# A change to a kernel

A Trainium2 kernel in raw Bass. Each change is traced through the code before it is run; then its result is given, and at the end why.

## The inputs

From the reference program:

~~~python
kernel_name = 'mk_xattn_ffn_d2_seqx_r4_f1dec4'
~~~

The reference program's inputs, by name, type and shape:

~~~text
x: float32 [4, 512, 512]
ctx_1024: float32 [4, 512, 256]
L0_xattn_Wq: float32 [128, 256]
L0_xattn_bq: float32 [128]
L0_xattn_Wk: float32 [128, 256]
L0_xattn_bk: float32 [128]
L0_ffn_gate_cp: float32 [8134]
L0_ffn_up_cp: float32 [8134]
L0_ffn_down_cp: float32 [8134]
L1_xattn_in_proj_w: float32 [512, 256]
L1_xattn_conv_w: float32 [512, 1, 4]
L1_xattn_conv_b: float32 [512]
L1_xattn_x_proj_w: float32 [48, 512]
L1_xattn_dt_proj_w: float32 [512, 16]
L1_xattn_dt_proj_b: float32 [512]
L1_xattn_A_log: float32 [512, 16]
L1_xattn_D: float32 [512]
L1_ffn_gate_kernel: float32 [512, 32]
L1_ffn_gate_proj: float32 [32, 512, 192]
L1_ffn_up_proj: float32 [32, 512, 192]
L1_ffn_down_proj: float32 [32, 192, 512]
~~~

## The kernel

This version passes the check below. Parts that the changes do not touch are left out, as marked.

~~~python
from contextlib import ExitStack
import numpy as np
import concourse.bass as bass
from concourse import mybir
ds = bass.ds
F32 = mybir.dt.float32
F32R = mybir.dt.float32r
U8, I32, U32 = mybir.dt.uint8, mybir.dt.int32, mybir.dt.uint32
ALU = mybir.AluOpType
ACT = mybir.ActivationFunctionType
AX = mybir.AxisListType.X
P = 128
NB, L, D = 4, 512, 512
DC = 256
KC = D // P
LT = L // P
NT = NB * LT
DK = 128
DI, NS, R, TAPS = 512, 16, 16, 4
INTER = 2048
NE, M, TOPK = 32, 192, 8
EPS = 1e-5
NCTRL = max(16, int(INTER * D / 128.9))
GW = 2 * P
NG = INTER // GW
IPAD = INTER + L
ROW = D + NE + 1
REGION = NB * L + P
UNROLL = 8
NTILE = -(-(NB * L * TOPK // P + NE - 1) // UNROLL) * UNROLL
NMETA = NTILE + UNROLL
NSLOT, NRAW = 4, 2
SPLIT_AHEAD, LOAD_AHEAD = 2, 3
FIELDS = 11
BASE, EXPERT, SLOT, FIRST, LOADS, SPLITS, LOAD_RAW, SPLIT_RAW, SPLIT_SLOT, GO, RLOADS = range(FIELDS)
def spline_constants():
    n = INTER * D
    t = np.linspace(0.0, NCTRL - 1.0, n, dtype=np.float64)
    i = np.clip(np.floor(t).astype(np.int64), 0, NCTRL - 2)
    t0, ia = t[::P], i[::P]
    ib = np.minimum(ia + 1, NCTRL - 2)
    r = (NCTRL - 1.0) / (n - 1)
    cubic = 0.5 * np.array([[0, -1, 2, -1], [2, 0, -5, 3], [0, 1, 4, -3], [0, 0, -1, 1]], np.float64)
    table = np.zeros((KC, 2, 4, 4, IPAD))
    taps = np.full((KC, 2, 4, IPAD), -1, np.int64)
    for ab, ix in enumerate((ia, ib)):
        f = (t0 - ix).reshape(INTER, KC).T
        for j in range(4):
# ... lines 49 to 53 left out
            taps[:, ab, j, :INTER] = np.clip(ix + j - 1, 0, NCTRL - 1).reshape(INTER, KC).T
    powers = np.zeros((KC, 2, 4, 4, KC, 2, P))
    y = np.arange(P) * r
# ... lines 57 to 60 left out
    second = (i.reshape(-1, P) != ia[:, None]).T.astype(np.uint8)
    by_gate = second.reshape(P, NG, GW, KC).transpose(1, 0, 3, 2).reshape(NG, P, KC * GW)
    by_down = second.reshape(P, D, NG, 2).transpose(2, 0, 3, 1).reshape(NG, P, 2 * D)
    masks = np.zeros((NG + 2, P, KC * GW + 2 * D), np.uint8)
    masks[:NG] = np.concatenate([by_gate, by_down], 2)
    return (table.reshape(P, IPAD).astype(np.float32), taps, powers.reshape(P, KC * 2 * P).astype(np.float32), masks)
def build(nc, a):
# ... lines 68 to 73 left out
    with ctx:
        X = ctx.enter_context(nc.sbuf_tensor("X", [P, NT, D], F32))
        ident = ctx.enter_context(nc.sbuf_tensor("ident", [P, P], F32))
        negA = ctx.enter_context(nc.sbuf_tensor("negA", [P, KC, NS], F32))
        bank = [ctx.enter_context(nc.psum_tensor(f"bank{i}", [P, 512], F32)) for i in range(8)]
        block_a(nc, a, X, ident, negA, bank, dt_d, dtu_d, du_d, bc_d)
        with ExitStack() as s:
            hT = s.enter_context(nc.sbuf_tensor("hT", [P, KC, NB * L], F32))
            Rt = [s.enter_context(nc.sbuf_tensor(f"R{n}", [P, IPAD], F32)) for n in ("gate", "up", "down")]
            powers = s.enter_context(nc.sbuf_tensor("powers", [P, KC, 2, P], F32))
            block_b0(nc, a, X, ident, bank, hT, Rt, powers)
            block_b(nc, a, X, negA, bank, hT, Rt, powers, dt_d, dtu_d, du_d, bc_d, y_d)
        meta = ctx.enter_context(nc.sbuf_tensor("meta", [1, FIELDS, NMETA], I32))
        block_c(nc, a, X, ident, bank, meta, y_d, rows_d)
        block_d(nc, a, ident, bank, meta, rows_d)
def mem(nc, s, block_name):
    def sb(name, shape, dt=F32):
        return s.enter_context(nc.sbuf_tensor(f"{block_name}_{name}", shape, dt))
    def sem(name):
        return s.enter_context(nc.semaphore(f"{block_name}_{name}"))
    return sb, sem
def block_a(nc, a, X, ident, negA, bank, dt_d, dtu_d, du_d, bc_d):
    with ExitStack() as s:
        sb, sem = mem(nc, s, "A")
# ... lines 98 to 106 left out
        xn, XT = sb("xn", [P, LT, D]), sb("XT", [P, KC, L])
# ... lines 108 to 112 left out
        pos, ex, one, ln = (sb(n, [P, KC, L]) for n in ("pos", "ex", "one", "ln"))
        dtv, dtu, du = (sb(n, [P, KC, L]) for n in ("dtv", "dtu", "du"))
        ld_x, ld_w, ld_ctx = sem("ld_x"), sem("ld_w"), sem("ld_ctx")
        qk_ps, qk_sb = sem("qk_ps"), sem("qk_sb")
        in_ps, conv_seed, conv_step, conv_done, u_done = (sem(n) for n in ("in_ps", "conv_seed", "conv_step", "conv_done", "u_done"))
        passed = sem("passed")
        ln_var, ln_root = sem("ln_var"), sem("ln_root")
        ln_step, xn_done, xT_ps, xT_sb = sem("ln_step"), sem("xn_done"), sem("xT_ps"), sem("xT_sb")
        e_ps, row_max, att_exp, att_inv, att_done = (sem(n) for n in ("e_ps", "row_max", "att_exp", "att_inv", "att_done"))
        aT_ps, aT_sb, o_ps, x1_done = sem("aT_ps"), sem("aT_sb"), sem("o_ps"), sem("x1_done")
        xd_ps, xd_sb, dt_ps, dt_abs, dt_pos = (sem(n) for n in ("xd_ps", "xd_sb", "dt_ps", "dt_abs", "dt_pos"))
        sp_exp, sp_one, sp_ln, sp_fix, sp_sum, dt_done = (sem(n) for n in ("sp_exp", "sp_one", "sp_ln", "sp_fix", "sp_sum", "dt_done"))
        dtu_done, du_done, stored, negA_exp, negA_done = (sem(n) for n in ("dtu_done", "du_done", "stored", "negA_exp", "negA_done"))
# ... lines 126 to 128 left out
        def _(sp):
            for dst, name in ((ident[:, :], "ident"), (wqT[:, :, :], "wqT"), (wkT[:, :, :], "wkT"), (bq[:, :], "bq"),
# ... lines 131 to 136 left out
            with sp.Fori(0, NB) as b:
                sp.wait_ge(in_ps, b * 4)
                sp.dma_start(ctxT[:, :, :], a["ctxT"][ds(b, 1)].rearrange("o p c l -> p (o c) l")).then_inc(ld_ctx, 16)
                for wait, dst, src in ((xd_sb, bc_d[ds(b, 1)].rearrange("o n l -> (o n) l"), xdbl[R:R + 2 * NS, :]),
                                       (dt_done, dt_d[ds(b, 1)].rearrange("o k p l -> p (o k) l"), dtv[:, :, :]),
                                       (du_done, du_d[ds(b, 1)].rearrange("o k p l -> p (o k) l"), du[:, :, :]),
                                       (dtu_done, dtu_d[ds(b, 1)].rearrange("o k p l -> p (o k) l"), dtu[:, :, :])):
# ... lines 144 to 147 left out
        def _(pe):
            pe.wait_ge(ld_w, 16 * NW)
            with pe.Fori(0, NB) as b:
                pe.wait_ge(ld_ctx, b * 16 + 16)
                for n, w in enumerate((wqT, wkT)):
                    for c in range(2):
                        mm = pe.matmul(bank[n][:, :], w[:, c, :], ctxT[:, c, :], start=c == 0, stop=c == 1)
                    mm.then_inc(qk_ps, 1)
                for e in range(KC):
                    for c in range(2):
                        mm = pe.matmul(bank[2 + e][:, :], inwT[:, c, e * P:(e + 1) * P], ctxT[:, c, :], start=c == 0, stop=c == 1)
                    mm.then_inc(in_ps, 1)
                pe.wait_ge(xn_done, b * 4 + 4)
                for k in range(KC):
                    if k == 2:
                        pe.wait_ge(qk_sb, b * 2 + 2)
                    for t in range(LT):
                        mm = pe.transpose(bank[(6 + k) % 8][:, t * P:(t + 1) * P], xn[:, t, k * P:(k + 1) * P], ident[:, :])
                    mm.then_inc(xT_ps, 1)
# ... lines 167 to 171 left out
                for k in range(KC):
                    mm = pe.matmul(bank[6][0:R + 2 * NS, :], xpT[:, k, :], u[:, k, :], start=k == 0, stop=k == KC - 1)
                mm.then_inc(xd_ps, 1)
# ... lines 175 to 178 left out
                for k in range(KC):
                    for m in range(4):
                        mm = pe.transpose(bank[2 + k][:, m * P:(m + 1) * P], att[:, m, k * P:(k + 1) * P], ident[:, :])
                    mm.then_inc(aT_ps, 1)
# ... lines 183 to 185 left out
                for t in range(LT):
                    for k in range(KC):
                        mm = pe.matmul(bank[(7, 0, 1, 6)[t]][:, :], XT[:, k, t * P:(t + 1) * P], attT[:, k, :], start=k == 0, stop=k == KC - 1)
                    mm.then_inc(o_ps, 1)
                pe.wait_ge(x1_done, b * 4 + 4)
        @block.scalar
        def _(act):
            act.wait_ge(ld_w, 16 * NW)
            act.activation(alog[:, :, :], alog[:, :, :], ACT.Exp).then_inc(negA_exp, 1)
            with act.Fori(0, NB) as b:
# ... lines 196 to 201 left out
                for e in range(KC):
                    act.wait_ge(in_ps, b * 4 + e + 1)
                    act.activation(conv[:, e, :], bank[2 + e][:, :], ACT.Copy, scale=convw[:, e, TAPS - 1:TAPS]).then_inc(conv_seed, 1)
                for k in range(2):
                    act.wait_ge(xT_ps, b * 4 + k + 1)
                    act.activation(XT[:, k, :], bank[6 + k][:, :], ACT.Copy).then_inc(xT_sb, 1)
# ... lines 208 to 212 left out
                for k in range(2, 4):
                    act.wait_ge(xT_ps, b * 4 + k + 1)
                    act.activation(XT[:, k, :], bank[k - 2][:, :], ACT.Copy).then_inc(xT_sb, 1)
                act.wait_ge(xd_ps, b + 1)
                act.wait_ge(stored, b * 64)
                act.activation(xdbl[:, :], bank[6][0:R + 2 * NS, :], ACT.Copy).then_inc(xd_sb, 1)
# ... lines 219 to 226 left out
                for k in range(2):
                    act.wait_ge(aT_ps, b * 4 + k + 1)
                    act.activation(attT[:, k, :], bank[2 + k][:, :], ACT.Copy).then_inc(aT_sb, 1)
# ... lines 230 to 232 left out
        def _(v):
            v.wait_ge(negA_exp, 1)
            v.tensor_scalar(negA[:, :, :], alog[:, :, :], -1.0, None, ALU.mult).then_inc(negA_done, 1)
            v.wait_ge(ld_x, 16 * NB)
            with v.Fori(0, NB) as b:
                for t in range(LT):
                    i = v.bn_stats(st[:, t, :], X[:, ds(b * LT + t, 1), :])
# ... lines 240 to 250 left out
                for t in range(LT):
                    v.tensor_scalar(xn[:, t, :], X[:, ds(b * LT + t, 1), :].rearrange("p o n -> p (o n)"), mv[:, t, 0:1], rstd[:, t:t + 1],
                                    ALU.subtract, ALU.mult).then_inc(xn_done, 1)
                for e in range(KC):
                    v.wait_ge(conv_seed, b * 4 + e + 1)
                    for j in range(1, TAPS):
                        i = v.scalar_tensor_tensor(out=conv[:, e, j:], in0=bank[2 + e][:, 0:L - j],
                                                   scalar=convw[:, e, TAPS - 1 - j:TAPS - j], in1=conv[:, e, j:],
                                                   op0=ALU.mult, op1=ALU.add)
# ... lines 260 to 269 left out
                for k in range(KC):
                    i = v.tensor_scalar(du[:, k, :], u[:, k, :], Dp[:, k:k + 1], None, ALU.mult)
# ... lines 272 to 275 left out
                for m in range(4):
                    v.tensor_scalar(att[:, m, :], att[:, m, :], rinv[:, m:m + 1], None, ALU.mult).then_inc(att_done, 1)
# ... lines 278 to 285 left out
                v.scalar_tensor_tensor(out=ex[:, :, :], in0=one[:, :, :], scalar=-1.0, in1=ex[:, :, :], op0=ALU.add, op1=ALU.subtract).then_inc(sp_fix, 1)
                v.wait_ge(sp_fix, b + 1)
                v.tensor_tensor(pos[:, :, :], pos[:, :, :], ex[:, :, :], ALU.subtract).then_inc(sp_sum, 1)
# ... lines 289 to 291 left out
                for t in range(LT):
                    v.wait_ge(o_ps, b * 4 + t + 1)
                    v.tensor_tensor(X[:, ds(b * LT + t, 1), :].rearrange("p o n -> p (o n)"), bank[(7, 0, 1, 6)[t]][:, :],
                                    X[:, ds(b * LT + t, 1), :].rearrange("p o n -> p (o n)"), ALU.add).then_inc(x1_done, 1)
        @block.gpsimd
        def _(g):
            with g.Fori(0, NB) as b:
# ... lines 299 to 306 left out
                g.tensor_tensor(dtu[:, :, :], dtv[:, :, :], u[:, :, :], ALU.mult).then_inc(dtu_done, 1)
# ... lines 308 to 323 left out
def ln_tile(v, X, t, mv, rstd, out):
    mean, scale = (c.rearrange("p o -> p o") for c in (mv[:, ds(t, 1), 0], rstd[:, ds(t, 1)]))
    return v.tensor_scalar(out, X[:, ds(t, 1), :].rearrange("p o n -> p (o n)"), mean, scale, ALU.subtract, ALU.mult)
def block_b0(nc, a, X, ident, bank, hT, Rt, powers):
    with ExitStack() as s:
        sb, sem = mem(nc, s, "B0")
        table = sb("table", [P, IPAD])
        st, mv, rstd, xn = sb("st", [P, NT, 6]), sb("mv", [P, NT, 2]), sb("rstd", [P, NT]), sb("xn", [P, 2, D])
        stats, root = sem("stats"), sem("root")
        ld, ln_step, xn_done, tr, hT_done, r_done = (sem(n) for n in ("ld", "ln_step", "xn_done", "tr", "hT_done", "r_done"))
        block = s.enter_context(nc.Block())
        @block.sync
        def _(sp):
            sp.dma_start(table[:, :], a["table"]).then_inc(ld, 16)
            sp.dma_start(powers[:, :, :, :], a["powers"]).then_inc(ld, 16)
            for n, name in enumerate(("gate", "up", "down")):
# ... lines 340 to 342 left out
        def _(g):
            g.wait_ge(ld, 16 * 14)
            for n in range(3):
                g.tensor_tensor(Rt[n][:, :], Rt[n][:, :], table[:, :], ALU.mult).then_inc(r_done, 1)
# ... lines 347 to 355 left out
        def _(pe):
            with pe.Fori(0, NT // 2) as pair:
                for j in range(2):
                    pe.wait_ge(xn_done, pair * 2 + j + 1)
                    pe.wait_ge(hT_done, pair * 2)
                    for k in range(KC):
                        mm = pe.transpose(bank[j][:, k * P:(k + 1) * P], xn[:, j, k * P:(k + 1) * P], ident[:, :])
                    mm.then_inc(tr, 1)
        @block.scalar
        def _(act):
            ln_root(act, rstd, stats, root, 0)
            with act.Fori(0, NT // 2) as pair:
                for j in range(2):
                    act.wait_ge(tr, pair * 2 + j + 1)
                    act.activation(hT[:, :, ds((pair * 2 + j) * P, P)], bank[j][:, :].rearrange("p (k l) -> p k l", k=KC), ACT.Copy).then_inc(hT_done, 1)
def block_b(nc, a, X, negA, bank, hT, Rt, powers, dt_d, dtu_d, du_d, bc_d, y_d):
    with ExitStack() as s:
        sb, sem = mem(nc, s, "B")
# ... lines 374 to 376 left out
        Wd = [sb(f"Wd{i}", [P, 2, D]) for i in range(2)]
        words = [sb(f"masks{i}", [P, GW + D // 2], I32) for i in range(2)]
        msk = [w[:, :].bitcast(U8) for w in words]
        sil = [sb(f"sil{i}", [P, L]) for i in range(2)]
# ... lines 381 to 384 left out
        dA, dBu, S = (sb(n, [P, NR, L]) for n in ("dA", "dBu", "S"))
        prod = sb("prod", [P, NQ, L])
        ld_dt, ld_yac = sem("ld_dt"), sem("ld_yac")
        ld_bc, ld_msk = [sem(f"ld_bc{i}") for i in range(2)], [sem(f"ld_msk{i}") for i in range(2)]
        g_ps, u_ps, sil_done, inter_done, y_ps, add_done = (sem(n) for n in ("g_ps", "u_ps", "sil_done", "inter_done", "y_ps", "add_done"))
        passed = sem("passed")
        w_ps, w_first, w_done = sem("w_ps"), sem("w_first"), sem("w_done")
        dA_done, dBu_done, s_done, prod_done, yac_done, stored = (sem(n) for n in ("dA_done", "dBu_done", "s_done", "prod_done", "yac_done", "stored"))
# ... lines 393 to 395 left out
        def w_unit(unit, buf):
            if unit < 4:
                w = (Wg, Wu)[unit // 2][buf]
                return w[:, 2 * (unit % 2):2 * (unit % 2) + 2, :].rearrange("p c i -> p (c i)")
            return Wd[buf][:, unit - 4, :]
        def unit_order():
            return {(4 * h + 1 + unit // 2, unit % 2): (1 - h, unit) for h in range(2) for unit in range(NU)}
        UNITS = unit_order()
        COUNT = {k: n for n, k in enumerate(sorted(UNITS))}
        @block.sync
        def _(sp):
            sp.dma_start(words[0][:, :], a["masks"][0]).then_inc(ld_msk[0], 16)
            with sp.Fori(0, NB) as b:
                sp.wait_ge(s_done, b * IT)
                sp.dma_start(dtv[:, :, :], dt_d[ds(b, 1)].rearrange("o k p l -> p (o k) l")).then_inc(ld_dt, 16)
                sp.dma_start(dtu[:, :, :], dtu_d[ds(b, 1)].rearrange("o k p l -> p (o k) l")).then_inc(ld_dt, 16)
                for j in range(8):
# ... lines 413 to 416 left out
                    for m, t in ((0, Bb), (NS, Cb)):
                        src = bc_d[ds(b, 1), m + 2 * j:m + 2 * j + 2, :].rearrange("o n l -> o (n l)").broadcast_to([P, 2 * L])
                        sp.dma_start(t[j % 2][:, :, :].rearrange("p n l -> p (n l)"), src).then_inc(ld_bc[j % 2], 16)
                    if j == 0:
                        sp.wait_ge(stored, b * 16)
                        sp.dma_start(yac[:, :, :], du_d[ds(b, 1)].rearrange("o k p l -> p (o k) l")).then_inc(ld_yac, 16)
                        sp.wait_ge(w_done, b * 2 * NU + NU)
                        sp.dma_start(words[1][:, :], a["masks"][ds(b * 2 + 1, 1)].rearrange("o p n -> (o p) n")).then_inc(ld_msk[1], 16)
                    if j == 4:
                        sp.dma_start(words[0][:, :], a["masks"][ds(b * 2 + 2, 1)].rearrange("o p n -> (o p) n")).then_inc(ld_msk[0], 16)
                sp.wait_ge(yac_done, b * IT + IT)
                sp.dma_start(y_d[ds(b, 1)].rearrange("o k p l -> p (o k) l"), yac[:, :, :]).then_inc(stored, 16)
            sp.wait_ge(stored, NB * 16)
        def pe_unit(pe, unit, buf, b, done):
            pe.wait_ge(w_done, done)
            col = b * L + buf * GW if buf else b * L
            for ab, ps in enumerate((WA, WB)):
                if unit < 4:
                    for c in range(2):
                        cc = 2 * (unit % 2) + c
                        mm = pe.matmul(ps[:, c * GW:(c + 1) * GW], powers[:, cc, ab, :], Rt[unit // 2][:, ds(col, GW)], start=True, stop=True)
                else:
                    mm = pe.matmul(ps[:, :], powers[:, 2 * buf + unit - 4, ab, :], Rt[2][:, ds(b, D, 4)], start=True, stop=True)
            mm.then_inc(w_ps, 1)
        def act_unit(act, unit, buf, n):
            act.wait_ge(w_ps, n + 1)
            act.activation(w_unit(unit, buf), WA[:, :], ACT.Copy).then_inc(w_first, 1)
        def dve_unit(v, unit, buf, n, masks):
            v.wait_ge(ld_msk[buf], masks)
            v.wait_ge(w_first, n + 1)
            v.sem_inc(passed)
            m = msk[buf][:, (unit % 2) * 2 * GW:(unit % 2 + 1) * 2 * GW] if unit < 4 else msk[buf][:, 4 * GW + (unit - 4) * D:4 * GW + (unit - 3) * D]
            v.copy_predicated(w_unit(unit, buf), m, WB[:, :]).then_inc(w_done, 1)
        @block.tensor
        def _(pe):
            for unit in range(NU):
                pe_unit(pe, unit, 0, 0, unit)
            with pe.Fori(0, NB) as b:
                def w_slot(j, pos):
                    if (j, pos) in UNITS:
                        buf, unit = UNITS[(j, pos)]
                        n = NU + COUNT[(j, pos)]
                        pe_unit(pe, unit, buf, b if buf else b + 1, b * 2 * NU + n)
                def gate_up(j, ch):
# ... lines 461 to 463 left out
                    for ps, W, done in ((G[ch], Wg[w], g_ps), (U[ch], Wu[w], u_ps)):
                        for k in range(KC):
                            mm = pe.matmul(ps[:, :], W[:, k, ch * P:(ch + 1) * P], hT[:, k, tb * L:(tb + 1) * L], start=k == 0, stop=k == KC - 1)
                        mm.then_inc(done, 1)
                def down(j):
                    w = j // 4
                    pe.wait_ge(inter_done, b * 16 + 2 * j + 2)
                    for t in range(LT):
                        n = 4 * j + t
                        pe.wait_ge(add_done, b * 32 + max(n - 1, 0))
                        for ch in range(2):
                            mm = pe.matmul(Yb[t % 2][:, :], inter[j % 2][:, ch, t * P:(t + 1) * P], Wd[w][:, ch, :], start=ch == 0, stop=ch == 1)
                        mm.then_inc(y_ps, 1)
                for j in range(8):
# ... lines 478 to 482 left out
                    if j:
                        down(j - 1)
                    gate_up(j, 1)
                down(7)
        @block.scalar
        def _(act):
            for unit in range(NU):
                act_unit(act, unit, 0, unit)
            with act.Fori(0, NB) as b:
                def silu(j, ch):
# ... lines 493 to 495 left out
                    act.activation(sil[ch][:, :], G[ch][:, :], ACT.Silu).then_inc(sil_done, 1)
# ... lines 497 to 501 left out
                for j in range(8):
                    for pos in range(2):
                        if (j, pos) in UNITS:
                            buf, unit = UNITS[(j, pos)]
                            act_unit(act, unit, buf, b * 2 * NU + NU + COUNT[(j, pos)])
# ... lines 507 to 510 left out
        def _(v):
            for unit in range(NU):
                dve_unit(v, unit, 0, unit, 16)
            with v.Fori(0, NB) as b:
                def mult(j, ch):
# ... lines 516 to 522 left out
                    v.tensor_tensor(inter[j % 2][:, ch, :], U[ch][:, :], sil[ch][:, :], ALU.mult).then_inc(inter_done, 1)
# ... lines 524 to 527 left out
                def drive(j, i):
# ... lines 529 to 532 left out
                    v.tensor_tensor(dBu[:, n % NR, :], dtu[:, i % 4, :], Bb[j % 2][:, i // 4, :], ALU.mult).then_inc(dBu_done, 1)
                def scan(n):
# ... lines 535 to 537 left out
                    v.tensor_tensor_scan(S[:, n % NR, :], dA[:, n % NR, :], dBu[:, n % NR, :], 0.0, ALU.mult, ALU.add).then_inc(s_done, 1)
                v.wait_ge(ld_dt, b * 32 + 32)
                for j in range(8):
                    for i in range(8):
# ... lines 542 to 544 left out
                        if i == 0 and j:
                            mult(j - 1, 1)
                        if i == 3:
                            mult(j, 0)
                        if i >= 4 and j:
                            add(j - 1, i - 4)
                        if i in (0, 4) and (j, i // 4) in UNITS:
                            buf, unit = UNITS[(j, i // 4)]
                            dve_unit(v, unit, buf, b * 2 * NU + NU + COUNT[(j, i // 4)], b * 16 + (16 if buf else 32))
                scan(IT - 1)
                mult(7, 1)
# ... lines 556 to 558 left out
        def _(g):
            with g.Fori(0, NB) as b:
                def weigh(n):
# ... lines 562 to 566 left out
                    g.tensor_tensor(prod[:, n % NQ, :], S[:, n % NR, :], Cb[j % 2][:, i // 4, :], ALU.mult).then_inc(prod_done, 1)
# ... lines 568 to 578 left out
def block_c(nc, a, X, ident, bank, meta, y_d, rows_d):
    with ExitStack() as s:
        sb, sem = mem(nc, s, "C")
# ... lines 582 to 584 left out
        z, yg = sb("z", [P, LT, D]), sb("yg", [P, LT, L])
        gk, hT = sb("gk", [P, KC, NE]), sb("hT", [P, LT, D])
        row = [sb(f"row{i}", [P, LT, ROW]) for i in range(2)]
        tok = sb("tok", [P, NT], I32)
        before, ones = sb("before", [P, P]), sb("ones", [P, P])
# ... lines 590 to 601 left out
        stats, root, ln_step, ln_var, ln_rooted = sem("stats"), sem("root"), sem("ln_step"), sem("ln_var"), sem("ln_rooted")
        ld_y, ld_c = [sem(f"ld_y{i}") for i in range(2)], sem("ld_c")
        z_in, z_done, g_done, yT_ps, x2_done, h_in, h_ps, h_sb, lg_ps = (sem(n) for n in ("z_in", "z_done", "g_done", "yT_ps", "x2_done", "h_in", "h_ps", "h_sb", "lg_ps"))
        passed = sem("passed")
        r_step, r_in, r_exp, chosen_done, rank_ps, where_done, scattered, fill_done = (
            sem(n) for n in ("r_step", "r_in", "r_exp", "chosen_done", "rank_ps", "where_done", "scattered", "fill_done"))
        fT_ps, need_done, ends_ps, past_done, meta_ps, m_step, padrow_done, stored = (
            sem(n) for n in ("fT_ps", "need_done", "ends_ps", "past_done", "meta_ps", "m_step", "padrow_done", "stored"))
# ... lines 610 to 616 left out
        def _(sp):
# ... lines 618 to 623 left out
            sp.dma_start(out[NT * P:NT * P + P, :], pad[:, 0:D]).then_inc(stored, 16)
# ... lines 625 to 631 left out
            for e in range(NE):
                first = sp.value_load(padrow[0:1, e:e + 1], min_val=e * REGION, max_val=(e + 1) * REGION - P)
                sp.dma_start(rows_d[ds(first, P), :], pad[:, :]).then_inc(stored, 16)
# ... lines 635 to 647 left out
        def _(v):
            ln_statistics(v, X, st, mv, rstd, stats, root, 0)
            v.wait_ge(ld_c, 16 * len(consts))
            def one(t):
                return t[:, :].rearrange("p (t o) -> p t o", o=1).broadcast_to([P, LT, NE])
            def batch(base, h):
# ... lines 654 to 663 left out
                v.tensor_tensor(yg[:, :, :], y[h][:, :, :], z[:, :, :], ALU.mult).then_inc(g_done, 1)
                for t in range(LT):
                    v.wait_ge(yT_ps, base * 4 + t + 1)
                    x = X[:, ds(base * LT + t, 1), :].rearrange("p o n -> p (o n)")
# ... lines 668 to 670 left out
                for t in range(LT):
                    i = v.bn_stats(st2[:, t, :], X[:, ds(base * LT + t, 1), :])
# ... lines 673 to 684 left out
                for t in range(LT):
                    v.tensor_scalar(row[h][:, t, 0:D], X[:, ds(base * LT + t, 1), :].rearrange("p o n -> p (o n)"), mv2[:, t, 0:1],
                                    rstd2[:, t:t + 1], ALU.subtract, ALU.mult).then_inc(h_in, 1)
                v.tensor_copy(row[h][:, :, ROW - 1:ROW].bitcast(I32), tok[:, ds(base * LT, LT)].rearrange("p (t o) -> p t o", o=1))
# ... lines 689 to 691 left out
                v.tensor_tensor(lg[:, :, :], logits, one(mx), ALU.subtract).then_inc(r_in, 1)
# ... lines 693 to 695 left out
                step(v.tensor_tensor(pr[:, :, :], ex[:, :, :], one(inv), ALU.mult), 4)
# ... lines 697 to 704 left out
                step(v.tensor_tensor(rest[:, :, :], chosen[:, :, :], pr[:, :, :], ALU.mult), 8)
                step(v.tensor_reduce(tsum[:, :], rest[:, :, :], AX, ALU.add), 9)
                step(v.reciprocal(tinv[:, :], tsum[:, :]), 10)
                step(v.tensor_tensor(row[h][:, :, D:D + NE], rest[:, :, :], one(tinv), ALU.mult), 11)
                v.wait_ge(rank_ps, base + 1)
                ranks = bank[1][:, 0:LT * NE].rearrange("p (t e) -> p t e", t=LT)
                step(v.tensor_tensor(place[:, :, :], ranks, fill[:, :].rearrange("p (o e) -> p o e", o=1).broadcast_to([P, LT, NE]), ALU.add), 12)
                step(v.tensor_tensor(place[:, :, :], place[:, :, :], chosen[:, :, :], ALU.mult), 13)
# ... lines 713 to 737 left out
            step(v.tensor_tensor(dd[:, :], tau0[:, :], sc[:, :], ALU.subtract))
            step(v.tensor_scalar(f0[:, :], dd[:, :], float(P), None, ALU.mult))
            step(v.scalar_tensor_tensor(out=f1[:, :], in0=ev[:, :], scalar=float(REGION), in1=f0[:, :], op0=ALU.mult, op1=ALU.add))
# ... lines 741 to 745 left out
            for f, ahead in ((LOADS, LOAD_AHEAD), (SPLITS, SPLIT_AHEAD)):
                step(v.scalar_tensor_tensor(out=meta[:, f, :], in0=ev[:, :], scalar=float(NE - 1 - ahead), in1=f0[:, :], op0=ALU.is_le, op1=ALU.mult))
            for f, ahead, size in ((SLOT, 0, NSLOT), (LOAD_RAW, LOAD_AHEAD, NRAW), (SPLIT_RAW, SPLIT_AHEAD, NRAW), (SPLIT_SLOT, SPLIT_AHEAD, NSLOT)):
                step(v.tensor_scalar(i0[:, :], ev[:, :], float(ahead), None, ALU.add))
                step(v.tensor_scalar(meta[:, f, :], i0[:, :], size - 1, None, ALU.bitwise_and))
            step(v.tensor_scalar(i0[:, :], sc[:, :], UNROLL - 1.0, None, ALU.add))
# ... lines 752 to 754 left out
        def _(act):
            ln_root(act, rstd, stats, root, 0)
            with act.Fori(0, NB) as b:
                act.wait_ge(z_in, b + 1)
                act.activation(z[:, :, :], z[:, :, :], ACT.Silu).then_inc(z_done, 1)
                act.wait_ge(ln_var, b + 1)
                act.activation(rstd2[:, :], rstd2[:, :], ACT.Sqrt).then_inc(ln_rooted, 1)
                for t in range(LT):
                    act.wait_ge(h_ps, b * 4 + t + 1)
                    act.activation(hT[:, t, :], bank[4 + t][:, :], ACT.Copy).then_inc(h_sb, 1)
                act.wait_ge(r_in, b + 1)
                act.activation(ex[:, :, :], lg[:, :, :], ACT.Exp).then_inc(r_exp, 1)
        @block.tensor
        def _(pe):
            pe.wait_ge(ld_c, 16 * len(consts))
            with pe.Fori(0, NB // 2) as pair:
                for h in range(2):
                    b = pair * 2 + h
                    pe.wait_ge(g_done, b + 1)
                    for t in range(LT):
                        for k in range(KC):
                            mm = pe.transpose(bank[t][:, k * P:(k + 1) * P], yg[:, k, t * P:(t + 1) * P], ident[:, :])
                        mm.then_inc(yT_ps, 1)
                    for t in range(LT):
                        pe.wait_ge(h_in, b * 4 + t + 1)
                        for k in range(KC):
                            mm = pe.transpose(bank[4 + t][:, k * P:(k + 1) * P], row[h][:, t, k * P:(k + 1) * P], ident[:, :])
                        mm.then_inc(h_ps, 1)
                    for t in range(LT):
                        pe.wait_ge(h_sb, b * 4 + t + 1)
                        for k in range(KC):
                            mm = pe.matmul(bank[0][:, t * NE:(t + 1) * NE], hT[:, t, k * P:(k + 1) * P], gk[:, k, :], start=k == 0, stop=k == KC - 1)
                    mm.then_inc(lg_ps, 1)
                    pe.wait_ge(chosen_done, b + 1)
                    for t in range(LT):
                        for q in range(t):
                            pe.matmul(bank[1][:, t * NE:(t + 1) * NE], ones[:, :], chosen[:, q, :], start=q == 0, stop=False)
                        pe.matmul(bank[1][:, t * NE:(t + 1) * NE], before[:, :], chosen[:, t, :], start=t == 0, stop=True)
                    for t in range(LT):
                        mm = pe.matmul(bank[2][:, 0:NE], ones[:, :], chosen[:, t, :], start=t == 0, stop=t == LT - 1)
                    mm.then_inc(rank_ps, 1)
                    pe.wait_ge(fill_done, b + 1)
            pe.transpose(bank[3][0:NE, 0:P], fill[:, :], ident[:, :]).then_inc(fT_ps, 1)
            pe.wait_ge(need_done, 1)
            pe.matmul(bank[4][0:NE, 0:1], incl[:, :], need[:, :], start=True, stop=True).then_inc(ends_ps, 1)
            pe.wait_ge(past_done, 1)
            pe.matmul(bank[5][0:1, 0:NMETA], ones[0:NE, 0:1], past[:, :], start=True, stop=True)
            pe.matmul(bank[6][0:1, 0:NMETA], need[:, :], past[:, :], start=True, stop=True).then_inc(meta_ps, 1)
# ... lines 803 to 823 stand in the diff
        def field(eng, f, tile, hi):
            return eng.value_load(meta[0:1, f, ds(tile, 1)], min_val=0, max_val=hi)
        def slot(t, i):
            return t[:, ds(i, 1), :].rearrange("p o n -> p (o n)")
        @block.sync
        def _(sp):
            def load_w(e, i):
                sp.dma_start(slot(raw_gu, i), a["wgu"][ds(e, 1)].rearrange("o p n -> p (o n)")).then_inc(ld_w, 16)
                sp.dma_start(slot(raw_d, i), a["wd"][ds(e, 1)].rearrange("o p n -> p (o n)")).then_inc(ld_w, 16)
            load_w(0, 0)
            for i in range(UNROLL):
                first = field(sp, BASE, i, NE * REGION)
                sp.dma_start(rows[i][:, :], rows_d[ds(first, P), :]).then_inc(ld_rows[i], 16)
            sp.wait_ge(ld_w, 32)
            load_w(1, 1)
            sp.wait_ge(ld_w, 64)
            sp.wait_ge(w_split, 1)
            load_w(2, 0)
            with sp.Fori(0, NTILE // UNROLL) as q:
                with sp.If(field(sp, GO, q * UNROLL, 1) > 0):
                    for i in range(UNROLL):
                        t = q * UNROLL + i
                        with sp.If(field(sp, LOADS, t, 1) > 0):
                            e, buf = field(sp, EXPERT, t, NE - 1 - LOAD_AHEAD), field(sp, LOAD_RAW, t, NRAW - 1)
                            sp.wait_ge(ld_w, (e + LOAD_AHEAD) * 32)
                            sp.sem_inc(passed)
                            sp.wait_ge(w_split, e + (LOAD_AHEAD - NRAW + 1))
                            sp.sem_inc(passed)
                            load_w(e + LOAD_AHEAD, buf)
                        first = field(sp, BASE, t + UNROLL, NE * REGION)
                        sp.wait_ge(added[i % 4], 32 * q + 16 * (i // 4 + 2))
                        sp.sem_inc(passed)
                        sp.dma_start(rows[i][:, :], rows_d[ds(first, P), :]).then_inc(ld_rows[i], 16)
            count = field(sp, RLOADS, NMETA - 1, 16 * (NTILE // UNROLL + 1))
            for i in range(UNROLL):
                sp.wait_ge(ld_rows[i], count)
                sp.sem_inc(passed)
            sp.wait_ge(ld_w, 32 * NE)
        @block.tensor
        def _(pe):
            def turn_rows(i):
                for k in range(KC):
                    mm = pe.transpose(pT[:, k * P:(k + 1) * P], rows[i][:, k * P:(k + 1) * P], ident[:, :])
                mm.then_inc(xT_ps, 1)
            def split_products(ps, hi, lo, whi, wlo, n, last):
                pe.matmul(ps, hi, whi, start=n == 0, stop=False)
                pe.matmul(ps, hi, wlo, start=False, stop=False)
                return pe.matmul(ps, lo, whi, start=False, stop=last)
            def gate_up(buf, i):
                for k in range(KC):
                    x, w = slice(k * P, (k + 1) * P), slice(k * GUW, (k + 1) * GUW)
                    whi, wlo = (t[:, ds(buf, 1), w].rearrange("p o n -> p (o n)") for t in (gu_hi, gu_lo))
                    mm = split_products(pgu[i % 2][:, 0:GUW], xT_hi[i % 2][:, x], xT_lo[i % 2][:, x], whi, wlo, k, k == KC - 1)
                mm.then_inc(gu_ps, 1)
            pe.wait_ge(ld_rows[0], 16)
            turn_rows(0)
            buf = field(pe, SLOT, 0, NSLOT - 1)
            pe.wait_ge(w_split, 1)
            pe.wait_ge(xT_sb, 1)
            gate_up(buf, 0)
            pe.wait_ge(ld_rows[1], 16)
            turn_rows(1)
            with pe.Fori(0, NTILE // UNROLL) as q:
                with pe.If(field(pe, GO, q * UNROLL, 1) > 0):
                    for i in range(UNROLL):
                        t = q * UNROLL + i
# ... lines 890 to 897 stand in the diff
                        gate_up(next_buf, i + 1)
                        j = (i + 2) % UNROLL
# ... lines 900 to 909 stand in the diff
            def turn(n, i):
                act.wait_ge(xT_ps, n + 1)
                act.activation(xT_hi[i % 2][:, :], pT[:, :], ACT.Copy).then_inc(xT_first, 1)
            def silu(n, i):
                act.wait_ge(gu_ps, n + 1)
# ... lines 915 to 921 stand in the diff
                if e == 0:
                    turn(0, 0)
            silu(0, 0)
            turn(1, 1)
            with act.Fori(0, NTILE // UNROLL) as q:
                with act.If(field(act, GO, q * UNROLL, 1) > 0):
                    for i in range(UNROLL):
                        t = q * UNROLL + i
                        silu(t + 1, i + 1)
                        turn(t + 2, i + 2)
                        with act.If(field(act, SPLITS, t, 1) > 0):
                            e = field(act, EXPERT, t, NE - 1 - SPLIT_AHEAD)
                            raw, buf = field(act, SPLIT_RAW, t, NRAW - 1), field(act, SPLIT_SLOT, t, NSLOT - 1)
                            act.wait_ge(ld_w, (e + SPLIT_AHEAD + 1) * 32)
                            act.sem_inc(passed)
                            split_hi(raw, buf)
        @block.vector
        def _(v):
# ... lines 940 to 950 stand in the diff
            with v.Fori(0, NTILE // UNROLL) as q:
                with v.If(field(v, GO, q * UNROLL, 1) > 0):
# ... lines 953 to 961 stand in the diff
                        v.tensor_copy(ysb[i][:, :], py[i % 2][:, :]).then_inc(y_sb, 1)
        @block.gpsimd
        def _(g):
            def split_lo(raw, buf):
                g.tensor_tensor(slot(gu_lo, buf), slot(raw_gu, raw), slot(gu_hi, buf), ALU.subtract)
# ... lines 967 to 972 stand in the diff
            with g.Fori(0, NTILE // UNROLL) as q:
                with g.If(field(g, GO, q * UNROLL, 1) > 0):
                    for i in range(UNROLL):
                        t = q * UNROLL + i
                        done = 32 * q + 16 * (i // 4 + 1)
                        with g.If(field(g, FIRST, t, 1) > 0):
                            for j in range(4):
                                g.wait_ge(added[j], done + (16 if j < i % 4 else 0))
                            g.sem_inc(passed)
                        g.wait_ge(added[i % 4], done)
                        g.wait_ge(y_sb, t + 1)
                        g.sem_inc(passed)
                        g.indirect_dma_start(a["out"], bass.IndirectOffsetOnAxis(ap=rows[i][:, ROW - 1:ROW].bitcast(U32), axis=0),
                                             ysb[i][:, :], None, compute_op=ALU.add).then_inc(added[i % 4], 16)
                        with g.If(field(g, SPLITS, t, 1) > 0):
                            e = field(g, EXPERT, t, NE - 1 - SPLIT_AHEAD)
                            raw, buf = field(g, SPLIT_RAW, t, NRAW - 1), field(g, SPLIT_SLOT, t, NSLOT - 1)
                            g.wait_ge(w_hi, e + (SPLIT_AHEAD + 1))
                            g.sem_inc(passed)
                            split_lo(raw, buf)
def kernel(**inputs):
    import concourse.bacc as bacc
    from concourse.bass_utils import run_bass_kernel_spmd as run
    x = {k: np.ascontiguousarray(v) for k, v in inputs.items()}
    table, taps, powers, masks = spline_constants()
    def chunked(w):
        return w.reshape(-1, P, w.shape[-1]).transpose(1, 0, 2)
    def windows(cp):
# ... lines 1001 to 1007 stand in the diff
        "x": x["x"],
        "ctxT": x["ctx_1024"].transpose(0, 2, 1).reshape(NB, 2, P, L).transpose(0, 2, 1, 3),
        "wqT": chunked(x["L0_xattn_Wq"].T), "wkT": chunked(x["L0_xattn_Wk"].T),
        "bq": x["L0_xattn_bq"].reshape(P, 1), "bk": x["L0_xattn_bk"].reshape(P, 1),
        "inwT": chunked(x["L1_xattn_in_proj_w"].T),
        "convw": x["L1_xattn_conv_w"].reshape(KC, P, TAPS).transpose(1, 0, 2),
        "convb": x["L1_xattn_conv_b"].reshape(KC, P).T,
        "xpT": chunked(x["L1_xattn_x_proj_w"].T), "dpT": x["L1_xattn_dt_proj_w"].T,
        "dpb": x["L1_xattn_dt_proj_b"].reshape(KC, P).T, "Dp": x["L1_xattn_D"].reshape(KC, P).T,
        "alog": chunked(x["L1_xattn_A_log"]),
        "taps_gate": windows(x["L0_ffn_gate_cp"]), "taps_up": windows(x["L0_ffn_up_cp"]),
        "taps_down": windows(x["L0_ffn_down_cp"]),
        "gk": chunked(x["L1_ffn_gate_kernel"]),
        "wgu": gu, "wd": down,
        "tok": np.arange(NB * L, dtype=np.int32).reshape(NT, P).T,
        "before": np.triu(np.ones((P, P), np.float32), 1), "ones": np.ones((P, P), np.float32),
        "fill": np.tile(region, (P, 1)), "neg_base": -region[:, None], "incl": np.triu(np.ones((NE, NE), np.float32)),
        "pad": np.zeros((P, ROW - 1), np.float32), "pad_tok": NB * L + np.arange(P, dtype=np.int32)[:, None],
        "tau": np.tile(tiles, (NE, 1)), "tau0": tiles[None],
        "ident": np.eye(P, dtype=np.float32), "table": table, "powers": powers.reshape(P, KC, 2, P), "masks": masks.view(np.int32),
    }
    nc = bacc.Bacc("TRN2", target_bir_lowering=False, num_devices=1)
    a, sent = {}, {}
    for name, v in arrays.items():
        sent[f"in_{name}"] = np.ascontiguousarray(v)
        a[name] = nc.dram_tensor(f"in_{name}", v.shape, mybir.dt.from_np(v.dtype), kind="ExternalInput").ap()
    a["out"] = nc.dram_tensor("out_x", (NB * L + P, D), F32, kind="ExternalOutput").ap()
    build(nc, a)
    return run(nc, [sent], core_ids=[0]).results[0]["out_x"][:NB * L].reshape(NB, L, D)
~~~

## The check

Each version is built for the chip and then run in the instruction-level simulator with its race detector on. The run must end, and the outputs must be finite and agree with the reference within bounds. A version can fail by a data race, a semaphore race, a deadlock, NaN or inf, wrong values, a read of memory that it has not written, or a refusal by the build. The simulator fills memory that was never written with NaN and refuses most reads of bytes that still belong to an earlier tile. The race detector takes semaphore waits and drains, with what follows from them, as order. Queue order serves between TensorE's matmuls and transposes, except in the row-tile case below; on another engine it does not order a compute instruction's write after an earlier compute instruction's read, whatever the distance. It also counts as data races, when nothing orders them, two engines on one PSUM bank and 32-partition quadrant, reads included; two matmuls from different row tiles of one tiling mode into one bank and quadrant; and two Pool instructions in which different Q7 cores both read or both write the same 16 partitions, the cores being counted from each operand's start partition. A wait on an engine's compute instruction covers its earlier compute instructions. Most reads of SBUF or PSUM bytes last written under another tensor's name are refused, padding included.

## Change 1, to the kernel above

~~~diff
--- before.py
+++ after.py
@@ -803,21 +803,21 @@
 def block_d(nc, a, ident, bank, meta, rows_d):
     with ExitStack() as s:
         sb, sem = mem(nc, s, "D")
-        GUW, MH = 2 * M, M // 2
-        raw_gu, raw_d = sb("raw_gu", [P, NRAW, KC * GUW]), sb("raw_d", [MH, NRAW, 2 * D])
+        GUW = 2 * M
+        raw_gu, raw_d = sb("raw_gu", [P, NRAW, KC * GUW]), sb("raw_d", [P, NRAW, 2 * D])
         gu_hi, gu_lo = (sb(f"gu_{h}", [P, NSLOT, KC * GUW], F32R) for h in ("hi", "lo"))
-        d_hi, d_lo = (sb(f"d_{h}", [MH, NSLOT, 2 * D], F32R) for h in ("hi", "lo"))
+        d_hi, d_lo = (sb(f"d_{h}", [P, NSLOT, 2 * D], F32R) for h in ("hi", "lo"))
         rows = [sb(f"rows{i}", [P, ROW]) for i in range(UNROLL)]
         xT_hi, xT_lo = ([sb(f"xT_{h}{i}", [P, KC * P], F32R) for i in range(2)] for h in ("hi", "lo"))
-        sil, inner = [sb(f"sil{i}", [P, M]) for i in range(2)], [sb(f"inner{i}", [P, M]) for i in range(2)]
-        iT_hi, iT_lo = ([sb(f"iT_{h}{i}", [MH, 2 * P], F32R) for i in range(2)] for h in ("hi", "lo"))
+        sil, inner = [sb(f"sil{i}", [P, M]) for i in range(2)], [sb(f"inner{i}", [P, 2 * P]) for i in range(2)]
+        iT_hi, iT_lo = ([sb(f"iT_{h}{i}", [P, 2 * P], F32R) for i in range(2)] for h in ("hi", "lo"))
         ysb = [sb(f"y{i}", [P, D]) for i in range(UNROLL)]
         first_counts = sb("first_counts", [1, 4])
         pT, piT, pgu, py = bank[0], bank[1], [bank[2], bank[3]], [bank[4], bank[5]]
         ld_rows, ld_w = [sem(f"ld_rows{i}") for i in range(UNROLL)], sem("ld_w")
         added = [sem(f"added{i}") for i in range(4)]
         passed = sem("passed")
-        w_hi, w_split = sem("w_hi"), sem("w_split")
+        w_hi, w_split, zeroed = sem("w_hi"), sem("w_split"), sem("zeroed")
         xT_ps, xT_first, xT_sb, gu_ps, sil_done, inner_done, iT_ps, iT_first, iT_sb, y_ps, y_sb = (
             sem(n) for n in ("xT_ps", "xT_first", "xT_sb", "gu_ps", "sil_done", "inner_done", "iT_ps", "iT_first", "iT_sb", "y_ps", "y_sb"))
         block = s.enter_context(nc.Block())
@@ -890,8 +890,8 @@
                         buf, next_buf = field(pe, SLOT, t, NSLOT - 1), field(pe, SLOT, t + 1, NSLOT - 1)
                         next_expert = field(pe, EXPERT, t + 1, NE - 1)
                         pe.wait_ge(inner_done, t + 1)
-                        for c in range(2):
-                            mm = pe.transpose(piT[0:MH, c * P:(c + 1) * P], inner[i % 2][:, c * MH:(c + 1) * MH], ident[:, :])
+                        pe.transpose(piT[:, 0:P], inner[i % 2][:, 0:P], ident[:, :])
+                        mm = pe.transpose(piT[:, P:2 * P], inner[i % 2][:, P:2 * P], ident[:, :])
                         mm.then_inc(iT_ps, 1)
                         pe.wait_ge(xT_sb, t + 2)
                         pe.wait_ge(w_split, next_expert + 1)
@@ -900,10 +900,14 @@
                         pe.wait_ge(ld_rows[j], q * 16 + (16 if i + 2 < UNROLL else 32))
                         turn_rows(j)
                         pe.wait_ge(iT_sb, t + 1)
-                        for c in range(2):
-                            x, w = slice(c * P, (c + 1) * P), slice(c * D, (c + 1) * D)
-                            whi, wlo = (m[:, ds(buf, 1), w].rearrange("p o n -> p (o n)") for m in (d_hi, d_lo))
-                            mm = split_products(py[i % 2][:, :], iT_hi[i % 2][:, x], iT_lo[i % 2][:, x], whi, wlo, c, c == 1)
+                        hi_a = d_hi[:, ds(buf, 1), 0:D].rearrange("p o n -> p (o n)")
+                        lo_a, hi_b = (d_lo[:, ds(buf, 1), c * D:(c + 1) * D].rearrange("p o n -> p (o n)") for c in range(2))
+                        ps = py[i % 2][:, :]
+                        pe.matmul(ps, iT_hi[i % 2][:, 0:P], hi_a, start=True, stop=False)
+                        pe.matmul(ps, iT_hi[i % 2][:, 0:P], lo_a, start=False, stop=False)
+                        pe.matmul(ps, iT_hi[i % 2][:, P:2 * P], hi_b, start=False, stop=False)
+                        pe.matmul(ps, iT_lo[i % 2][:, 0:P], hi_a, start=False, stop=False)
+                        mm = pe.matmul(ps, iT_lo[i % 2][:, P:2 * P], hi_b, start=False, stop=True)
                         mm.then_inc(y_ps, 1)
         @block.scalar
         def _(act):
@@ -915,7 +919,9 @@
                 act.activation(sil[i % 2][:, :], pgu[i % 2][:, 0:M], ACT.Silu).then_inc(sil_done, 1)
             def split_hi(raw, buf):
                 act.activation(slot(gu_hi, buf), slot(raw_gu, raw), ACT.Copy)
-                act.activation(slot(d_hi, buf), slot(raw_d, raw), ACT.Copy).then_inc(w_hi, 1)
+                act.activation(d_hi[:, ds(buf, 1), 0:D].rearrange("p o n -> p (o n)"), raw_d[:, ds(raw, 1), 0:D].rearrange("p o n -> p (o n)"), ACT.Copy)
+                act.activation(d_hi[P // 2:P, ds(buf, 1), D:2 * D].rearrange("p o n -> p (o n)"),
+                               raw_d[P // 2:P, ds(raw, 1), D:2 * D].rearrange("p o n -> p (o n)"), ACT.Copy).then_inc(w_hi, 1)
             for e in range(SPLIT_AHEAD):
                 act.wait_ge(ld_w, 32 * e + 32)
                 split_hi(e, e)
@@ -940,11 +946,17 @@
             def weigh(tile, i):
                 col = field(v, EXPERT, tile, NE - 1)
                 v.wait_ge(sil_done, tile + 1)
-                v.scalar_tensor_tensor(out=inner[i % 2][:, :], in0=sil[i % 2][:, :], scalar=rows[i % UNROLL][:, ds(col + D, 1)],
-                                       in1=pgu[i % 2][:, M:2 * M], op0=ALU.mult, op1=ALU.mult).then_inc(inner_done, 1)
+                weight = rows[i % UNROLL][:, ds(col + D, 1)]
+                def twice(t):
+                    return t.rearrange("p (o n) -> p o n", o=1).broadcast_to([P, 2, M - P])
+                v.scalar_tensor_tensor(out=inner[i % 2][:, P:2 * P].rearrange("p (o n) -> p o n", o=2), in0=twice(sil[i % 2][:, P:M]), scalar=weight,
+                                       in1=twice(pgu[i % 2][:, M + P:2 * M]), op0=ALU.mult, op1=ALU.mult)
+                v.scalar_tensor_tensor(out=inner[i % 2][:, 0:P], in0=sil[i % 2][:, 0:P], scalar=weight,
+                                       in1=pgu[i % 2][:, M:M + P], op0=ALU.mult, op1=ALU.mult).then_inc(inner_done, 1)
             def turn_lo(tile, i):
                 v.wait_ge(xT_first, tile + 1)
                 v.tensor_tensor(xT_lo[i % 2][:, :], pT[:, :], xT_hi[i % 2][:, :], ALU.subtract).then_inc(xT_sb, 1)
+            v.memset(d_hi[0:P // 2, :, D:2 * D].bitcast(F32), 0.0).then_inc(zeroed, 1)
             turn_lo(0, 0)
             weigh(0, 0)
             turn_lo(1, 1)
@@ -953,9 +965,9 @@
                     for i in range(UNROLL):
                         t = q * UNROLL + i
                         v.wait_ge(iT_ps, t + 1)
-                        v.tensor_copy(iT_hi[i % 2][:, :], piT[0:MH, 0:2 * P]).then_inc(iT_first, 1)
+                        v.tensor_copy(iT_hi[i % 2][:, :], piT[:, 0:2 * P]).then_inc(iT_first, 1)
                         v.wait_ge(iT_first, t + 1)
-                        v.tensor_tensor(iT_lo[i % 2][:, :], piT[0:MH, 0:2 * P], iT_hi[i % 2][:, :], ALU.subtract).then_inc(iT_sb, 1)
+                        v.tensor_tensor(iT_lo[i % 2][:, :], piT[:, 0:2 * P], iT_hi[i % 2][:, :], ALU.subtract).then_inc(iT_sb, 1)
                         weigh(t + 1, i + 1)
                         turn_lo(t + 2, i + 2)
                         v.wait_ge(y_ps, t + 1)
@@ -967,6 +979,7 @@
                 g.tensor_tensor(slot(d_lo, buf), slot(raw_d, raw), slot(d_hi, buf), ALU.subtract).then_inc(w_split, 1)
             for e in range(SPLIT_AHEAD):
                 g.wait_ge(w_hi, e + 1)
+                g.wait_ge(zeroed, 1)
                 split_lo(e, e)
             for j in range(4):
                 g.dma_start(first_counts[0:1, j:j + 1], a["tau0"][0:1, j:j + 1]).then_inc(added[j], 16)
@@ -1001,7 +1014,8 @@
         return np.where(taps >= 0, cp[np.maximum(taps, 0)], np.float32(0)).reshape(KC * 2 * 4, IPAD)
     gu = np.concatenate([x["L1_ffn_gate_proj"], x["L1_ffn_up_proj"]], 2)
     gu = gu.reshape(NE, KC, P, 2 * M).transpose(0, 2, 1, 3).reshape(NE, P, KC * 2 * M)
-    down = x["L1_ffn_down_proj"].reshape(NE, 2, M // 2, D).transpose(0, 2, 1, 3).reshape(NE, M // 2, 2 * D)
+    down = x["L1_ffn_down_proj"]
+    down = np.concatenate([down[:, :P], np.concatenate([down[:, P:], down[:, P:]], 1)], 2)
     tiles = np.arange(NMETA, dtype=np.float32)
     region = np.arange(NE, dtype=np.float32) * REGION + 1
     arrays = {
~~~

### Trace

**Step 1. Inventory.**
- Allocations: `raw_d`, `d_hi`, `d_lo` go from 96 to 128 partitions. `inner` goes to `[P, 2*P]` and `iT_hi/lo` to 128 partitions.
- Semaphores: `zeroed` is new.
- PE turn: two transposes of 128 columns fill `piT[:, 0:256]` (bank 1).
- PE down product: six matmuls become five into `py[i % 2]` (banks 4, 5). `hi_a` comes from `d_hi`; `lo_a` and `hi_b` come from `d_lo`.
- ACT `split_hi`: the `d_hi` copy becomes two, the second on partitions 64–127 of columns D:2D.
- DVE `weigh`: two instructions, the first with a step-0 repeat. A `memset` of `d_hi[0:64, :, D:2*D]` increments `zeroed`.
- DVE `iT_hi/lo`: full 128 partitions.
- Pool: `g.wait_ge(zeroed, 1)` before `split_lo` in the prologue.
- Host: `down` becomes `[NE, 128, 1024]`, with rows 128–191 given twice.

**Step 2. Host layout and load.** `down[:, :P]` is [32,128,512]. The inner `concatenate(..., 1)` of two [32,64,512] pieces is [32,128,512], and joining on axis 2 gives [32,128,1024]. `slot(raw_d, i)` is [128,1024], so the DMA shapes match. On partition p, columns D:2D hold row 128 + (p mod 64).

**Step 3. Is `hi_b`, taken from `d_lo`, a wrong operand?** The generator runs c = 0, 1 over `d_lo`, so `hi_b = d_lo[:, buf, D:2D]`. Pool writes `d_lo = raw_d - d_hi`. On partitions 0–63 of the second half `d_hi` is zero, so `d_lo` is w rounded to the F32R output, which is the high part. On partitions 64–127 `d_hi` is the rounded w, so `d_lo` is the low part. One matmul against `hi_b` therefore gives x·w_hi + x·w_lo, provided both halves of the stationary operand carry the same x. The name misleads; the content is what the sum needs.

**Step 4. Does `inner` carry x twice?** M - P = 64. `twice(sil[:, P:M])` is [P,2,64] with step 0. The output `inner[:, P:2P]` is split with o=2, n=64, so columns 128–191 and 192–255 both receive inner 128–191. `pgu[..., M + P:2 * M]` is columns 320–383, the up projection's 128–191. The other instruction covers columns 0–127, with pgu 192–319. After the transpose, `piT[p, P:2P]` is inner[128 + p mod 64], which matches step 2's rows.

**Step 5. The product summed by hand.** The terms are x_hi·a_hi, x_hi·a_lo, x_hi·(b_hi + b_lo), x_lo·a_hi and x_lo·(b_hi + b_lo). That is the earlier three-term product, plus lo·lo on the second chunk. The first matmul has `start=True`, the next three `start=False`, and the last `stop=True`; all cover 128 partitions × 512 columns of one bank. `first_mm` clears the bank's bits once and the others add. No value shifts beyond rounding.

**Step 6. Who writes `d_hi[0:64, slot, D:2D]` before Pool reads it?** `v.memset(d_hi[0:P // 2, :, D:2 * D].bitcast(F32), 0.0)` covers all four slots. Pool reads slots 0 and 1 after `g.wait_ge(zeroed, 1)`. Slots 2 and 3 come later on the same Pool queue, past that satisfied wait. No later writer touches these bytes: ACT writes `[:, buf, 0:D]` and `[64:128, buf, D:2D]`. A second pass over slot 0 (expert 4) still finds zeros. The bitcast keeps the tensor name, so ownership holds.

**Step 7. Does the memset race with ACT?** Both start at the head of the block. The memset covers partitions 0–63, columns 512–1023 of each slot; ACT's first copy covers columns 0–511 and its second covers partitions 64–127. The bytes are disjoint, though the patterns interleave along the row. With accesses compared by their bytes, nothing overlaps.

**Step 8. `w_hi` with three ACT instructions.** Only the last increments. Pool's wait on it covers the two earlier copies by the stated rule. For e=0 Pool waits for 1 and for e=1 it waits for 2; in the loop it waits for `e + 3`, so the counts are unchanged. SP's reload of `raw_d` waits on `w_split`, incremented by Pool's `d_lo` subtract, which itself follows ACT's reads through `w_hi`.

**Step 9. `inner_done` with two DVE writes.** Only the second write increments, once per tile, so `pe.wait_ge(inner_done, t + 1)` keeps its count and covers the first write. At t=0 `inner[0]` is ready after the prologue `weigh(0, 0)`. In trip t, `weigh(t + 1)` rewrites `inner[(t+1) % 2]`, last read by transpose t-1. DVE has by then passed `v.wait_ge(iT_ps, t + 1)`, which covers it. At t=7 of a group, `i + 1` is 8: buffer 0, row 8 % 8 = 0. PSUM `pgu` is released through the same increment, after both reads.

**Step 10. `piT`.** PE rewrites bank 1 at tile t after `inner_done >= t + 1`, and `weigh(t)` follows the `iT_lo` subtract of tile t-1 on DVE. The widened read of partitions 96–127 is covered by the same chain, and both transposes write all 128 partitions, so DVE reads no unwritten PSUM. `iT_hi/lo[i % 2]` is rewritten after `iT_ps >= t + 1`; PE's queue holds the matmuls of tile t-2 before that, so the completion covers them.

**Step 11. Slot reuse.** ACT's split for e+2 in trip t follows `gu_ps >= t + 2`. PE's down matmuls of tile t-1 lie before that `gate_up`, so the old slot's readers are finished. The new matmuls stand in the same place.

**Step 12. Legality.** `scalar_tensor_tensor` has one PSUM tensor input, an SBUF `[P, 1]` scalar, and two free dims. The Trainium skill's PSUM page limits a VectorE instruction to one PSUM tensor input, which is met; all SBUF inputs start at partition 0. ACT at start partition 64 with 64 partitions is an ordinary quadrant start. Pool touches only SBUF, from partition 0. Is the F32 memset into an F32R tensor a refusal? The matmuls read only `d_hi[..., 0:D]`, which ACT writes as F32R; the zeroed bytes feed only Pool. The Trainium skill does not say how the builder tracks that rounding, so some risk stays.

**Step 13. Space and leftovers.** `inner` grows 512 bytes in all; the partition growth costs nothing. Block D's buffers total about 152,100 bytes, plus X, ident, negA and meta at about 40,900: near 193,000 of about 212,800. `MH` has no remaining use in printed lines, and `split_products` is still used by `gate_up`.

**Step 14. Weighing.** No fault is met on any traced schedule. The riskiest new access is Pool's read of the never-copied quarter of `d_hi`, closed by `g.wait_ge(zeroed, 1)` with the memset over all slots. What remains is builder treatment of the bitcast memset and of the step-0 operands. The forecast is a pass.

Verdict before the run: it passes the check (chance of passing: 84 in 100).

### Result

The version passed the check. It also gave the right result on a Trainium2 chip.

## Why change 1 passed

A near version failed with a data race:

~~~text
RaceCondition: Serialization hazard (Pool instruction with Q7 core 4 reading SBUF partitions 64-79 then Pool instruction with Q7 core 0 reading SBUF partitions 64-79): the earlier instruction is Pool instruction #661 and engine Pool is only synchronized with Pool instructions through #659 when the current instruction issues; two Q7 cores both reading, or both writing, the same 16 SBUF partitions at the same time can corrupt data and hang the Pool engine (seen on trn2 hardware). Make the Pool engine wait for the earlier instruction's completion before it issues the current one.
Earlier instruction:
[cut]
~~~

From that version to this one (the hunks that bear on the fault; 2 others are left out):

~~~diff
--- before.py
+++ after.py
@@ -807,5 +807,5 @@
         raw_gu, raw_d = sb("raw_gu", [P, NRAW, KC * GUW]), sb("raw_d", [P, NRAW, 2 * D])
         gu_hi, gu_lo = (sb(f"gu_{h}", [P, NSLOT, KC * GUW], F32R) for h in ("hi", "lo"))
-        d_hi, d_lo = sb("d_hi", [P, NSLOT, 2 * D], F32R), sb("d_lo", [P, NSLOT, D], F32R)
+        d_hi, d_lo = (sb(f"d_{h}", [P, NSLOT, 2 * D], F32R) for h in ("hi", "lo"))
         rows = [sb(f"rows{i}", [P, ROW]) for i in range(UNROLL)]
         xT_hi, xT_lo = ([sb(f"xT_{h}{i}", [P, KC * P], F32R) for i in range(2)] for h in ("hi", "lo"))
@@ -919,5 +920,7 @@
             def split_hi(raw, buf):
                 act.activation(slot(gu_hi, buf), slot(raw_gu, raw), ACT.Copy)
-                act.activation(slot(d_hi, buf), slot(raw_d, raw), ACT.Copy).then_inc(w_hi, 1)
+                act.activation(d_hi[:, ds(buf, 1), 0:D].rearrange("p o n -> p (o n)"), raw_d[:, ds(raw, 1), 0:D].rearrange("p o n -> p (o n)"), ACT.Copy)
+                act.activation(d_hi[P // 2:P, ds(buf, 1), D:2 * D].rearrange("p o n -> p (o n)"),
+                               raw_d[P // 2:P, ds(raw, 1), D:2 * D].rearrange("p o n -> p (o n)"), ACT.Copy).then_inc(w_hi, 1)
             for e in range(SPLIT_AHEAD):
                 act.wait_ge(ld_w, 32 * e + 32)
@@ -954,4 +957,5 @@
                 v.wait_ge(xT_first, tile + 1)
                 v.tensor_tensor(xT_lo[i % 2][:, :], pT[:, :], xT_hi[i % 2][:, :], ALU.subtract).then_inc(xT_sb, 1)
+            v.memset(d_hi[0:P // 2, :, D:2 * D].bitcast(F32), 0.0).then_inc(zeroed, 1)
             turn_lo(0, 0)
             weigh(0, 0)
@@ -973,10 +977,8 @@
             def split_lo(raw, buf):
                 g.tensor_tensor(slot(gu_lo, buf), slot(raw_gu, raw), slot(gu_hi, buf), ALU.subtract)
-                g.tensor_tensor(slot(d_lo, buf), raw_d[:, ds(raw, 1), 0:D].rearrange("p o n -> p (o n)"),
-                                d_hi[:, ds(buf, 1), 0:D].rearrange("p o n -> p (o n)"), ALU.subtract)
-                low = d_hi[P // 2:P, ds(buf, 1), D:2 * D].rearrange("p o n -> p (o n)")
-                g.tensor_tensor(low, raw_d[P // 2:P, ds(raw, 1), D:2 * D].rearrange("p o n -> p (o n)"), low, ALU.subtract).then_inc(w_split, 1)
+                g.tensor_tensor(slot(d_lo, buf), slot(raw_d, raw), slot(d_hi, buf), ALU.subtract).then_inc(w_split, 1)
             for e in range(SPLIT_AHEAD):
                 g.wait_ge(w_hi, e + 1)
+                g.wait_ge(zeroed, 1)
                 split_lo(e, e)
             for j in range(4):
~~~

The easiest break was in the Pool split of the second half of the down weights. The near version did it with an operand that starts at `P // 2`: `low = d_hi[P // 2:P, ...]`, together with `raw_d[P // 2:P, ...]`. The message states the rule: two Q7 cores that both read the same 16 partitions in two Pool instructions need a wait between them. A full-height instruction reads partitions 64-79 with core 4; one that starts at partition 64 reads them with core 0. The earlier instruction, #661, is likely the full-height `d_lo` subtract just before; the current one is the `low` subtract, the only Pool compute instruction in the printed code whose operands start at partition 64. Pool was synchronized only through #659.

This version leaves one `g.tensor_tensor(slot(d_lo, buf), slot(raw_d, raw), slot(d_hi, buf), ALU.subtract)`. Both Pool subtracts in `split_lo` now start at partition 0, so each core keeps its own 16 partitions. The half-height accesses are now in ACT's second copy (`d_hi[P // 2:P, ds(buf, 1), D:2 * D]`) and in the Vector engine's `memset`; the rule about Q7 cores concerns Pool instructions only.

The full-height read needs the other quarter of `d_hi` filled. `v.memset(d_hi[0:P // 2, :, D:2 * D].bitcast(F32), 0.0)` fills it for all four slots, and `g.wait_ge(zeroed, 1)` orders it before the first Pool read. The second half (columns D:2D) of the doubled-width `d_lo` then holds the high part on partitions 0-63 and the low part on 64-127.

The trace in hindsight. The forecast was right. Steps 3 and 6 decided it: the second half of `d_lo` holds high and low parts, and the memset with `g.wait_ge(zeroed, 1)` closes the new read. The Q7 core hazard was never raised; step 12 has the deciding fact, "Pool touches only SBUF, from partition 0", but only as a legality note. Step 12 left open how the builder treats the F32 memset into an F32R tensor, and step 14 added the step-0 operands; the build, the simulator and the chip run settle both for this kernel. Step 7 judged the memset and the ACT copies disjoint by bytes, and the passing check agrees.

To carry over. When a split of work gives one Pool instruction operands that start at another partition than its neighbour's, count the Q7 cores from each operand's start, and look for a Pool wait or an explicit drain between any two in which different cores both read, or both write, the same 16 partitions. If the odd half moves to another engine, check that the bytes it leaves out are filled and waited for before a full-height Pool read.
